# A change to a kernel

A Trainium2 kernel in raw Bass. Each change is traced through the code before it is run; then its result is given, and at the end why.

## The inputs

From the reference program:

~~~python
kernel_name = 'mk_hybrid_d1_jaxref_r8_52f1ac'
~~~

The reference program's inputs, by name, type and shape:

~~~text
L0_attn_a_x: float32 [1, 2048, 256]
L0_attn_a_Wq: float32 [256, 256]
L0_attn_a_bq: float32 [256]
L0_attn_a_Wk: float32 [64, 256]
L0_attn_a_bk: float32 [64]
L0_attn_a_Wv: float32 [64, 256]
L0_attn_a_bv: float32 [64]
L0_attn_a_Wo: float32 [256, 256]
L0_attn_a_bo: float32 [256]
L0_attn_b_Wq: float32 [256, 256]
L0_attn_b_Wk: float32 [256, 256]
L0_attn_b_Wv: float32 [256, 256]
L0_attn_b_Wo: float32 [256, 256]
L0_ffn_gate_W_packed: int32 [2048, 128]
L0_ffn_gate_scales: float32 [2048, 8]
L0_ffn_up_W_packed: int32 [2048, 128]
L0_ffn_up_scales: float32 [2048, 8]
L0_ffn_down_W_packed: int32 [256, 1024]
L0_ffn_down_scales: float32 [256, 64]
~~~

## The kernel

This version passes the check below. Parts that the changes do not touch are left out, as marked.

~~~python
from contextlib import ExitStack
import numpy as np
import concourse.bass as bass
from concourse import mybir
F32 = mybir.dt.float32
F32R = mybir.dt.float32r
I32 = mybir.dt.int32
BF16 = mybir.dt.bfloat16
ALU = mybir.AluOpType
ACT = mybir.ActivationFunctionType
AX = mybir.AxisListType
P = 128
S = 2048
D = 256
NB = S // P
KC = D // P
TW = 512
NT = S // TW
BT = TW // P
HD = 16
NHEAD = 16
GH = 4
NG = NHEAD // GH
QROWS = 3 * HD
HALF = 64
MAXROW = HALF - 1
MASKED = -1.0e30
F = 2048
NF = F // P
# ... lines 30 to 32 left out
VC = 32
WCH = 6 * P
class Tools:
    phases = 0
    whole = None
    def __init__(self, nc, ctx):
        self.nc, self.ctx = nc, ctx
        Tools.phases += 1
        self.at = Tools.phases
    def sb(self, name, shape, dt=F32):
        return self.ctx.enter_context(self.nc.sbuf_tensor(f"{name}_{self.at}", shape, dt))
    def ps(self, name, shape, dt=F32):
        return self.ctx.enter_context(self.nc.psum_tensor(f"{name}_{self.at}", shape, dt))
    def sem(self, name):
        return Tools.whole.enter_context(self.nc.semaphore(f"{name}_{self.at}"))
ONE = 1
# ... lines 49 to 57 stand in the diff
    pe.matmul(out, lh, rl, start=False, stop=False)
    return pe.matmul(out, lh, rh, start=False, stop=stop)
class Carve:
    def __init__(self, plain, rounded):
        self.regions, self.at = {False: plain, True: rounded}, {False: 0, True: 0}
    def take(self, shape, dt=F32):
        n, kind = 1, dt == F32R
        for d in shape:
            n *= d
        part = self.regions[kind][:, self.at[kind]:self.at[kind] + n]
        self.at[kind] += n
        if dt == I32:
            part = part.bitcast(dt)
        names = "abcd"[:len(shape)]
        sizes = {k: d for k, d in zip(names, shape)}
        return part if len(shape) == 1 else part.rearrange(f"p ({' '.join(names)}) -> p {' '.join(names)}", **sizes)
class Dequant:
    def __init__(self, t, carve, io, per):
        self.io, self.per = io, per
        NI = 3 * P
        self.pk = [carve.take((NI,), I32) for _ in range(2)]
        self.mg, self.sg = (carve.take((NI, 2), I32) for _ in range(2))
        self.r1, self.r2, self.mf, self.sf = (carve.take((NI * 2,)) for _ in range(4))
# ... lines 81 to 87 stand in the diff
        if j >= 2:
            sp.wait_ge(self.s_x, j - 1)
        for m, w in enumerate(("gate", "up")):
            sp.dma_start(self.pk[b][:, m * P:(m + 1) * P],
                         io[w].rearrange("(n p) k -> n p k", p=P)[bass.ds(n, 1), :, :].rearrange("o p k -> p (o k)")).then_inc(self.s_ld[b], 16)
        sp.dma_start(self.pk[b][:, 2 * P:3 * P].rearrange("p (h k) -> p h k", h=2),
                     io["down"].rearrange("(h p) k -> p h k", p=P)[:, :, bass.ds(n * 64, 64)]).then_inc(self.s_ld[b], 16)
    def unpack(self, dve, j):
# ... lines 96 to 101 left out
        op.then_inc(self.s_x, 1)
    def transpose(self, pe, j, part, out):
        pe.wait_ge(self.s_wv, j + 1)
        for c in range(3):
            at = (3 * part + c) * P
            last = pe.transpose(out[:, c * P:(c + 1) * P], self.wv[:, at:at + P], self.per["ident"][:, :])
        return last
# ... lines 109 to 115 stand in the diff
        for j in range(NF):
            n, b = j, j % 2
            done = [0]
            def step(op):
                op.then_inc(self.s_c, 1)
                done[0] += 1
                pool.wait_ge(self.s_c, n * CH + done[0])
# ... lines 123 to 139 left out
            pool.wait_ge(s_f, count(j))
            if j >= 2:
                pool.wait_ge(self.s_st[b], 16 * (j // 2))
            pool.tensor_copy(self.st[b][:, 0, :], self.wt[:, :]).then_inc(self.s_c, 1)
            pool.wait_ge(self.s_c, (n + 1) * CH)
            pool.tensor_tensor(self.st[b][:, 1, :], self.wt[:, :], self.st[b][:, 0, :].bitcast(F32),
                               ALU.subtract).then_inc(self.s_hl, 1)
# ... lines 147 to 158 stand in the diff
        self.sm = t.sb("ln_small", [P, 3, NB])
        self.s_c, self.s_xn, self.s_t, self.s_h, self.s_l = (t.sem(n) for n in ("ln_c", "ln_xn", "ln_t", "ln_h", "ln_l"))
    def stats(self, dve, tile):
        x, st, mv = self.per["x"], self.st, self.mv
        blocks = range(tile * BT, (tile + 1) * BT)
        done = tile * 14
        def chained(op, k):
            op.then_inc(self.s_c, 1)
            dve.wait_ge(self.s_c, done + k)
        for b in blocks:
            op = dve.bn_stats(st[:, b, :], x[:, b, :])
        chained(op, 1)
        for b in blocks:
            op = dve.bn_aggr(mv[:, b, :], st[:, b, :])
        chained(op, 2)
    def scales(self, dve, tile):
        mv, done = self.mv, tile * 14
        def chained(op, k):
            op.then_inc(self.s_c, 1)
            dve.wait_ge(self.s_c, done + k)
        c = slice(tile * BT, (tile + 1) * BT)
        ve, y, r = (self.sm[:, k, c] for k in range(3))
        chained(dve.tensor_scalar(ve, mv[:, c, 1], EPS, None, ALU.add), 3)
        chained(dve.tensor_scalar(r.bitcast(I32), ve.bitcast(I32), 1, None, ALU.logical_shift_right), 4)
        chained(dve.tensor_scalar(y.bitcast(I32), r.bitcast(I32), -1.0, float(0x5F375A00), ALU.mult, ALU.add), 5)
        for k in range(3):
            chained(dve.tensor_tensor(r, ve, y, ALU.mult), 6 + 3 * k)
            chained(dve.scalar_tensor_tensor(out=r, in0=r, scalar=-0.5, in1=y, op0=ALU.mult, op1=ALU.mult), 7 + 3 * k)
            chained(dve.scalar_tensor_tensor(out=y, in0=r, scalar=1.5, in1=y, op0=ALU.add, op1=ALU.mult), 8 + 3 * k)
    def norm(self, dve, tile):
        for b in range(BT):
            blk = tile * BT + b
            if tile:
                dve.wait_ge(self.s_t, blk - BT + 1)
            dve.tensor_scalar(self.xn[:, b, :], self.per["x"][:, blk, :], self.mv[:, blk, 0:1],
                              self.sm[:, 1, blk:blk + 1], ALU.subtract, ALU.mult).then_inc(self.s_xn, 1)
    def turn(self, pe, blk):
        pe.wait_ge(self.s_xn, blk + 1)
        n = len(self.slots)
        if blk >= n:
            pe.wait_ge(self.s_l, blk - n + 1)
        for k in range(KC):
# ... lines 201 to 207 stand in the diff
    def low(self, dve, blk):
# ... lines 209 to 216 stand in the diff
LEAD = 24
# ... lines 218 to 223 stand in the diff
    return [[("RL", t, f, 0)] for f in range(3)] if shared else [[("RL", t, f, a) for a in range(2)] for f in range(2)]
def attention_plan(extra):
    order = [(g, t) for g in range(NG) for t in (range(NT) if g % 2 == 0 else range(NT - 1, -1, -1))]
    pairs = [("M", g, t, qb, p, c) for g, t in order for qb in range(BT) for p in range(2) for c in range(t + 1)]
    first, ends, total = [], [], 0
# ... lines 229 to 232 left out
    def ahead(s):
# ... lines 234 to 236 left out
        for k in range(1, len(order) - 1):
            if first[k] <= s < first[k + 1] and (k < NT - 1 or k >= tail):
                start, end = ends[k] + (SLACK if k > 1 else 0), ends[k + 1] + SLACK
# ... lines 240 to 245 stand in the diff
    def pass_rows():
        for r in list(rows):
            r[1] -= 1
# ... lines 249 to 260 left out
    def opening(t, counts, beside=(), after_turn=()):
# ... lines 262 to 284 left out
    turned = {30: ("WL", 1), 36: ("W", 1), 42: ("WL", 2), 50: ("W", 2), 56: ("WL", 3), 64: ("W", 3)} if extra else {}
    late, due, s, step = [], [], 0, 0
    for g, t in order:
        for kb in range(BT * (t + 1)):
# ... lines 289 to 296 left out
            done = late.pop(0) if len(late) == LATE else None
            for h in range(GH):
                if done and h % 2 == 0:
                    at = done[2] - BT * done[1]
                    if at < 2 or h == (0 if at == BT - 1 else 2):
                        plan.append(("PV",) + done + (1 if at >= 2 else h // 2,))
# ... lines 303 to 315 stand in the diff
                    plan.append(x + (1 - h % 2,))
                    made += 1
                    if made % 2 == 0:
# ... lines 319 to 327 left out
            late.append((g, t, kb))
            step += 1
    for done in late:
# ... lines 331 to 337 stand in the diff
        self.shared = layer == "a"
        self.NKP = 1 if self.shared else 2
        self.VW = VC if self.shared else GH * VC
# ... lines 341 to 362 left out
class TileNorm:
    def __init__(self, t, per):
        self.per = per
# ... lines 366 to 368 left out
        self.s_c, self.s_xn = t.sem("ln_c"), t.sem("ln_xn")
# ... lines 370 to 374 left out
    def stats(self, dve, tile):
        x, st, mv = self.per["x"], self.st, self.mv
        blocks = range(tile * BT, (tile + 1) * BT)
        for b in blocks:
            op = dve.bn_stats(st[:, b, :], x[:, b, :])
        self.chained(dve, op)
        for b in blocks:
            op = dve.bn_aggr(mv[:, b, :], st[:, b, :])
        self.chained(dve, op)
    def scales(self, dve, tile, end):
        c = slice(tile * BT, end * BT)
        ve, y, r = (self.sm[:, k, c] for k in range(3))
        self.chained(dve, dve.tensor_scalar(ve, self.mv[:, c, 1], EPS, None, ALU.add))
        self.chained(dve, dve.tensor_scalar(r.bitcast(I32), ve.bitcast(I32), 1, None, ALU.logical_shift_right))
        self.chained(dve, dve.tensor_scalar(y.bitcast(I32), r.bitcast(I32), -1.0, float(0x5F375A00), ALU.mult, ALU.add))
        for k in range(3):
            self.chained(dve, dve.tensor_tensor(r, ve, y, ALU.mult))
            self.chained(dve, dve.scalar_tensor_tensor(out=r, in0=r, scalar=-0.5, in1=y, op0=ALU.mult, op1=ALU.mult))
            self.chained(dve, dve.scalar_tensor_tensor(out=y, in0=r, scalar=1.5, in1=y, op0=ALU.add, op1=ALU.mult))
    def norm(self, dve, out, blk):
        dve.tensor_scalar(out, self.per["x"][:, blk, :], self.mv[:, blk, 0:1],
                          self.sm[:, 1, blk:blk + 1], ALU.subtract, ALU.mult).then_inc(self.s_xn, 1)
def attention_block(nc, io, per, layer):
    rope = layer == "a"
    extra = rope
    with ExitStack() as ctx:
        t_ = Tools(nc, ctx)
        NPR = 4
# ... lines 403 to 411 stand in the diff
        shared, NKP = heads.shared, heads.NKP
        dq = Dequant(t_, late, io, per) if extra else None
        praw = t_.sb("probs", [P, NPR * GH * TW])
# ... lines 415 to 423 stand in the diff
        sel = early.take((4, P), F32R)
        vst = [early.take((BT, NV, VC)) for _ in range(2)]
# ... lines 426 to 436 left out
        ln = TileNorm(t_, per)
        ring = [t_.ps(f"ring{i}", [P, 2, TW]) for i in range(2)]
        ps_s = [t_.ps(f"ps_s{i}", [P, TW]) for i in range(NSB)]
        ps_o = t_.ps("ps_o", [P, TW])
# ... lines 441 to 447 stand in the diff
        s_row = [t_.sem(f"s_max_row{u}") for u in range(2)]
        s_h, s_hi, s_vz, s_v0 = (t_.sem(n) for n in ("s_high", "s_part_hi", "s_v_zero", "s_v_first"))
        s_out = [t_.sem(f"s_part_out{i}") for i in range(NST)]
        s_vd = [t_.sem(f"s_v_out{i}") for i in range(2)]
        if rope:
            s_m, s_id, s_wrot, s_add, s_lo = (t_.sem(n) for n in ("s_memset", "s_ident", "s_w_rot", "s_rope_sum", "s_part_lo"))
            s_wl = [t_.sem(f"s_w_in{i}") for i in range(2)]
            s_x = [t_.sem(f"s_x_in{i}") for i in range(NT)]
            s_bias, s_rope, s_later = t_.sem("s_bias_in"), t_.sem("s_rope_in"), t_.sem("s_scales_in")
            s_bs, s_ra = t_.sem("s_bias_sign"), t_.sem("s_rope_a")
        NF_T, N_OUT = 3 if rope else 2, 16 * 2
        order, plan = attention_plan(extra)
        rank = {x: k for k, x in enumerate(order)}
        def places(steps):
            return {y: n for n, y in enumerate(steps)}
        def second(y):
            return y[0] == "M" and (y[:6] in seen or seen.add(y[:6]))
# ... lines 465 to 474 stand in the diff
        half = [slice(HALF * h, HALF * (h + 1)) for h in range(2)]
        plain = [slice(HALF * h, HALF * h + MAXROW) for h in range(2)]
        shifted = half
        ident, above, below = per["half_ident"], per["above"], per["below"]
        w_groups = [(0, 3, 0), (3, 2, 3), (5, 4, 0), (9, 4, 4)]
        w_landed = [16 * 4, 16 * 2, 16 * 6, 16 * 10]
        def weights(g, part):
            first, n, at = w_groups[g]
            w = per["wt_a"] if first < 5 else per["wt_b"]
            return w[:, part, :, at * P:(at + n) * P].rearrange("p k (c n) -> p c k n", c=n)
        def weights_turned(g, slot):
            n = w_groups[g][1]
# ... lines 487 to 494 stand in the diff
            return slot[:, :, :].rearrange("p a n -> p (a n)")[:, b * VN:(b + 1) * VN]
        block = ctx.enter_context(nc.Block())
# ... lines 497 to 519 left out
        def _(sp):
# ... lines 521 to 542 left out
            def scratch(t, f):
# ... lines 544 to 548 left out
                for a, part in enumerate((hi, lo)):
                    if rope:
                        skip, count = (HD, 64) if f == 2 else (2 * HD, P)
# ... lines 552 to 557 left out
            for y in plan:
                if y[0] == "PJ":
                    scratch(y[1], y[2])
                elif y[0] == "VJ":
                    t = y[1]
                    sp.wait_ge(s_rd, ringed[y] + 1)
                    sp.dma_start(v_scr[t * BT:(t + 1) * BT, :, heads.VW:].rearrange("b p n -> p b n"),
# ... lines 565 to 572 stand in the diff
                elif y[0] == "LD":
                    _, g, k = y
                    if k == 0 and g == 1:
                        sp.wait_ge(heads.s_clr, heads.n_clear)
                        for t in range(NT):
                            written(sp, t)
                    elif k == 0:
# ... lines 580 to 585 stand in the diff
                    sp.wait_ge(s_e, scored[y] + 1)
# ... lines 587 to 594 stand in the diff
                n = ringed[y[:6]]
                if n >= 2:
                    pe.wait_ge(s_rd, n - 1)
                return ring[n % 2]
            def bank(y):
                n = scored[y]
                if n >= NSB:
# ... lines 602 to 608 stand in the diff
                for _ in range(n):
                    pe.matmul(out[:, 0:2 * P], ident[:, 0, :], ident[:, :, :].rearrange("p a n -> p (a n)"),
                              start=True, stop=True)
            beside = 0
            for y in plan:
                if y[0] == "F":
                    warm(y[1])
                elif y[0] == "FM":
                    beside = y[1]
# ... lines 618 to 720 left out
                elif y[0] == "PV":
                    _, g, t, kb, part = y
# ... lines 723 to 727 left out
                    for h in range(GH):
                        v = vg[g][:, kb, 0:VC] if shared else vg[g][:, kb, h * VC:(h + 1) * VC]
                        last = pe.matmul(ps_o[32 * h:32 * h + VC, c], v, pr[n % NPR][:, h, c],
# ... lines 731 to 736 stand in the diff
                    out = slot(y)
                    for b in range(BT):
                        last = pe.transpose(out[:, 0, b * P:(b + 1) * P], ot[:, b * P:(b + 1) * P], per["ident"][:, :])
                    last.then_inc(s_rf, 1)
        @block.scalar
        def _(act):
# ... lines 743 to 755 left out
                op.then_inc(s_wrot, 1)
            for y in plan:
# ... lines 758 to 763 stand in the diff
                    if rope and y[1] == 0:
                        rotated()
                elif y[0] == "PJ":
# ... lines 767 to 770 left out
                    if rope:
                        count = feats(y[2])[1]
# ... lines 773 to 812 left out
        def _(pool):
# ... lines 814 to 854 left out
                pool.tensor_tensor(pad[:, :], per["ident"][:, MAXROW:MAXROW + 1], per["ident"][:, P - 1:P], ALU.add).then_inc(s_pad, 1)
# ... lines 856 to 878 left out
            pool.wait_ge(s_rd, last_v)
            written(pool, NT - 2)
            written(pool, NT - 1)
            pool.wait_ge(s_e, laid_out(NT - 1))
            pool.wait_ge(s_v0, NT)
            heads.clear(pool, 1)
# ... lines 885 to 891 stand in the diff
                _, g, t, qb, p, c = y
                w = TW if c < t else (qb + 1) * P
                dve.tensor_reduce(mp[rank[y[1:3]] % 2][:, qb, 2 * p:2 * p + 2, c], ring[n % 2][:, :, 0:w], AX.X, ALU.max).then_inc(s_rd, 1)
# ... lines 895 to 929 left out
            for y in plan:
# ... lines 931 to 942 left out
                elif y[0] == "W":
                    dve.wait_ge(s_h, turned[y] + 1)
                    dve.tensor_tensor(weights(y[1], 1), weights_turned(y[1], ring[n % 2]), weights(y[1], 0).bitcast(F32),
                                      ALU.subtract).then_inc(s_rd, 1)
                elif y[0] == "TU":
# ... lines 948 to 953 stand in the diff
                    b = part_no(y) % NST
                    dve.wait_ge(s_hi, part_no(y) + 1)
                    dve.tensor_tensor(lo[b], ring[n % 2][:, :, :].rearrange("p a n -> p (a n)"), hi[b].bitcast(F32),
                                      ALU.subtract).then_inc(s_rd, 1)
# ... lines 958 to 974 left out
                elif y[0] == "M" and y in ends:
                    dve.wait_ge(s_rf, n + 1)
                    chunk_max(y[:6], n)
                    if y[3:6] == (BT - 1, 1, y[2]):
                        dve.wait_ge(s_rd, n + 1)
                        tile_max(y[1], y[2])
# ... lines 981 to 1041 stand in the diff
        t = Tools(nc, ctx)
        w = t.sb("w_mlp", [P, NF, 2, WCH], F32R)
        ps_g = [t.ps(f"ps_g{i}", [P, TW]) for i in range(2)]
        ps_u = [t.ps(f"ps_u{i}", [P, TW]) for i in range(2)]
        ps_d = t.ps("ps_d", [P, BT, D])
        ln = NormT(nc, t, per, [t.ps(f"ln_ps{i}", [P, KC, P]) for i in range(2)])
# ... lines 1048 to 1053 left out
        s_w = per["s_w"]
        s_gu, s_sq, s_arg, s_th, s_gl, s_i, s_ih, s_il, s_d, s_dx, s_out = (t.sem(n) for n in (
            "s_gu", "s_sq", "s_arg", "s_tanh", "s_gelu", "s_inter", "s_ih", "s_il", "s_down", "s_dx", "s_out"))
# ... lines 1057 to 1078 stand in the diff
                    pe.wait_ge(s_dx, ONE + i)
# ... lines 1080 to 1102 stand in the diff
                        down(i, n - LAG)
# ... lines 1104 to 1121 stand in the diff
                        act.wait_ge(s_th, ONE + i * NF + (n - 1))
                    act.activation(ta[n % 2][:, :], ps_g[n % 2][:, :], ACT.Square, scale=B ** 0.5).then_inc(s_sq, 1)
                for n in range(NF):
                    first(n)
                    act.wait_ge(s_arg, ONE + i * NF + (n + 1))
                    if not beside or n >= 2:
                        act.wait_ge(s_gl, ONE + i * NF + (n - 1))
                    act.activation(tb[n % 2][:, :], ta[n % 2][:, :], ACT.Tanh, scale=C).then_inc(s_th, 1)
                    if n:
                        third(i, n - 1)
# ... lines 1132 to 1165 stand in the diff
                    if not beside and n == LAG - 1:
                        add(i - 1)
                    dve.wait_ge(s_th, ONE + i * NF + (n + 1))
                    dve.scalar_tensor_tensor(out=tb[b][:, :], in0=tb[b][:, :], scalar=1.0, in1=ps_g[b][:, :],
                                             op0=ALU.add, op1=ALU.mult).then_inc(s_gl, 1)
                    dve.wait_ge(s_gl, ONE + i * NF + (n + 1))
                    if not beside or n >= 2:
                        dve.wait_ge(s_il, ONE + i * NF + (n - 1))
# ... lines 1174 to 1182 stand in the diff
        def _(pool):
            start_from_one(pool, [s_il])
            with pool.Fori(0, NT) as i:
                for n in range(NF):
                    pool.wait_ge(s_ih, ONE + i * NF + (n + 1))
                    pool.tensor_tensor(il[n % NI][:, :], ti[n % 2][:, :], ih[n % NI][:, :].bitcast(F32),
                                       ALU.subtract).then_inc(s_il, 1)
def attend(nc, io, per, layer):
# ... lines 1191 to 1197 stand in the diff
        Tools.whole = ctx
        t = Tools(nc, ctx)
# ... lines 1200 to 1205 stand in the diff
            "below": t.sb("mask_below", [P, 2, P], BF16),
            "q_scr": nc.dram_tensor("q_scr", (2, NHEAD * HD, S), F32, kind="Internal").ap(),
            "k_scr": nc.dram_tensor("k_scr", (2, NHEAD * HD, S), F32, kind="Internal").ap(),
# ... lines 1209 to 1215 stand in the diff
            per.update(wt_a=e.sb("w_t_a", [P, 2, KC, 5 * P], F32R), bo=e.sb("bo", [P, D]),
                       scales=e.sb("scales", [P, NF, 24]), consts=e.sb("consts", [P, 2]))
            attend(nc, io, per, "a")
# ... lines 1219 to 1233 left out
def kernel(**inputs):
# ... lines 1235 to 1237 left out
    arrays, io = {}, {}
    for key, a in [(k, inputs[n]) for k, n in _NAMES.items()] + list(shape_constants().items()):
        a = np.ascontiguousarray(a)
        arrays[f"in_{key}"] = a
        io[key] = nc.dram_tensor(f"in_{key}", a.shape, mybir.dt.from_np(a.dtype), kind="ExternalInput").ap()
# ... lines 1243 to 1246 left out
~~~

## The check

Each version is built for the chip and then run in the instruction-level simulator with its race detector on. The run must end, and the outputs must be finite and agree with the reference within bounds. A version can fail by a data race, a semaphore race, a deadlock, NaN or inf, wrong values, a read of memory that it has not written, or a refusal by the build. The simulator fills memory that was never written with NaN and refuses most reads of bytes that still belong to an earlier tile.

## Change 1, to the kernel above

~~~diff
--- before.py
+++ after.py
@@ -49,9 +49,6 @@
 def start_from_one(eng, sems):
     for sem in sems:
         eng.sem_inc(sem, ONE)
-def hold(eng, per, sem, value):
-    eng.wait_ge(sem, ONE + value)
-    eng.sem_inc(per["held"], 1)
 def split3(pe, out, lhs, rhs, start, stop):
     (lh, ll), (rh, rl) = lhs, rhs
     pe.matmul(out, ll, rh, start=start, stop=False)
@@ -81,7 +78,7 @@
         self.wv, self.wt = (carve.take((2 * NI,)) for _ in range(2))
         self.st = [carve.take((2, WCH), F32R) for _ in range(2)]
         self.s_ld = [t.sem(f"s_dq_ld{i}") for i in range(2)]
-        self.s_st = [t.sem(f"s_dq_st{i}") for i in range(2)]
+        self.s_st = per["s_st"] = [t.sem(f"s_dq_st{i}") for i in range(2)]
         self.s_x, self.s_c, self.s_wv, self.s_hl = (t.sem(n) for n in ("s_dq_x", "s_dq_c", "s_dq_wv", "s_dq_hl"))
     def load(self, sp, j):
         n, b, io = j, j % 2, self.io
@@ -109,7 +106,7 @@
     def fetch(self, act, j, part, src):
         act.wait_ge(self.s_hl, j)
         return act.activation(self.wt[:, part * WCH // 2:(part + 1) * WCH // 2], src[:, 0:WCH // 2], ACT.Copy)
-    def values(self, pool, s_f, count):
+    def values(self, pool, s_f, count, between):
         flat = lambda x: x[:, :, :].rearrange("p n k -> p (n k)")
         r1, r2, mf, sf = self.r1[:, :], self.r2[:, :], self.mf[:, :], self.sf[:, :]
         CH = 8
@@ -147,12 +144,11 @@
             pool.wait_ge(self.s_hl, n + 1)
             pool.dma_start(self.per["w_scr"][bass.ds(n, 1), :, :].rearrange("o p n -> p (o n)"),
                            self.st[b][:, :, :].bitcast(F32).rearrange("p a n -> p (a n)")).then_inc(self.s_st[b], 16)
-        for b in range(2):
-            pool.wait_ge(self.s_st[b], 16 * NF // 2)
+            between(j)
 class NormT:
     def __init__(self, nc, t, per, slots):
         self.nc, self.per, self.slots = nc, per, slots
-        self.xnt = t.sb("xnt", [P, 2, KC, S], F32R)
+        self.xnt = per["xnt"]
         self.xn = t.sb("xn", [P, BT, D])
         self.st = t.sb("ln_stats", [P, NB, 6])
         self.mv = t.sb("ln_meanvar", [P, NB, 2])
@@ -201,7 +197,7 @@
             op = pe.transpose(self.slots[blk % n][:, k, :], self.xn[:, blk % BT, k * P:(k + 1) * P], self.per["ident"][:, :])
         op.then_inc(self.s_t, 1)
     def part(self, hl, blk):
-        return self.xnt[:, hl, :, blk * P:(blk + 1) * P]
+        return self.xnt[:, hl, :, TW + blk * P:TW + (blk + 1) * P]
     def high(self, act, blk):
         act.wait_ge(self.s_t, blk + 1)
         act.activation(self.part(0, blk), self.slots[blk % len(self.slots)][:, :, :], ACT.Copy).then_inc(self.s_h, 1)
@@ -209,8 +205,8 @@
         dve.wait_ge(self.s_h, blk + 1)
         dve.tensor_tensor(self.part(1, blk), self.slots[blk % len(self.slots)][:, :, :], self.part(0, blk).bitcast(F32),
                           ALU.subtract).then_inc(self.s_l, 1)
-    def wait_tile(self, eng, tile):
-        eng.wait_ge(self.s_l, (tile + 1) * BT)
+    def wait_all(self, eng):
+        eng.wait_ge(self.s_l, NB - BT)
     def parts(self, k, cols):
         return self.xnt[:, 0, k, cols], self.xnt[:, 1, k, cols]
 SLACK = 14
@@ -218,6 +214,8 @@
 LOADS = 13
 WARM = {(0, 0): 8, (0, 1): 24}
 LATE = 2
+PRE = 2
+BO_AT = 4
 def projection(t, shared):
     return [("PJ", t, f) for f in range(3 if shared else 2)] + [("VJ", t)]
 def relayout(t, shared):
@@ -240,6 +238,9 @@
                 return min(total, start + (end - start) * (s - first[k]) // (first[k + 1] - first[k]))
         return min(total, max(e + SLACK - max(f - s, 0) for e, f in zip(ends, first)))
     plan, made, rows, turns = [], 0, [], []
+    def projected(t):
+        out = [("AT", t, 0), ("AT", t, 1), ("OP", t, 0), ("OP", t, 1)]
+        return out + [("MS", t), ("MN", t), ("MT", t)] if t == NT - 1 else out
     def after(x):
         if x[3:6] == (BT - 1, 1, x[2]):
             rows.append([("R", x[1], x[2]), 2 if x[1:3] == (0, 0) else 4])
@@ -303,13 +304,17 @@
                     if h:
                         pass_turns()
                     if h == 0 and at == BT - 1:
-                        turns.append([("O",) + done[:2], 3])
+                        turns.append([("O",) + done[:2], 3 if done[0] < NG - 1 else 1])
+                        if done[0] == NG - 1:
+                            turns += [[y, 2 + k] for k, y in enumerate(projected(done[1]))]
                 while rows and rows[0][0][1:] == (g, t):
                     pass_rows()
                 due += later.get(s, [])
                 if made % 2 == 0:
                     plan += due + [o for o, n in turns if n < 0]
                     due, turns = [], [o for o in turns if o[1] >= 0]
+                if (g, t, kb, h) == (NG - 1, NT - 2, 0, 0):
+                    plan += [("WP", n) for n in range(PRE)]
                 plan.append(("S", g, t, kb, h))
                 if made < ahead(s) or made % 2:
                     x = pairs[made // 2]
@@ -331,7 +336,9 @@
         for half in range(2):
             if half or done[2] - BT * done[1] < 2:
                 plan.append(("PV",) + done + (half,))
-    return order, plan + [o for o, _ in turns] + [("O",) + order[-1]]
+        plan += [o for o, _ in turns[:2]]
+        turns = turns[2:]
+    return order, plan + [o for o, _ in turns] + [("O",) + order[-1]] + projected(order[-1][1])
 class Heads:
     def __init__(self, t_, carves, per, layer):
         self.per, self.layer = per, layer
@@ -403,9 +410,10 @@
         NSB = 3
         NV = NG if rope else NHEAD
         VN = NV * HD
-        u_plain, r_plain = NB * (VC if rope else GH * VC), 8272 if rope else 5120
-        u_round, r_round = 2 * S + (S if rope else 2 * S), 9216 if rope else 8704
-        unit = [t_.sb("unit_plain", [P, u_plain]), t_.sb("unit_rounded", [P, u_round], F32R)]
+        u_plain, r_plain = NB * (VC if rope else GH * VC), 7424 if rope else 4096
+        r_round = 9216 if rope else 8704
+        xnt_ = per["xnt"]
+        unit = [t_.sb("unit_plain", [P, u_plain]), xnt_[:, :, :, :].rearrange("p a k s -> p (a k s)")]
         region = [t_.sb("region_plain", [P, r_plain]), t_.sb("region_rounded", [P, r_round], F32R)]
         early, late = Carve(*region), Carve(*region)
         heads = Heads(t_, [Carve(*unit), late], per, layer)
@@ -415,9 +423,9 @@
         probs = Carve(praw, None)
         pr = [probs.take((GH, TW)) for _ in range(NPR)]
         nat = Carve(praw, None).take((3, D))
-        nat_late = t_.sb("nat_late", [P, 4, D]) if rope else None
-        xnt = [early.take((2, KC, TW), F32R) for _ in range(2)]
-        xn = early.take((BT, D))
+        nat_late = t_.sb("nat_late", [P, 4, D])
+        xt = [early.take((2, KC, TW), F32R) for _ in range(2)]
+        xn = nat_late
         NST = 3 if rope else 2
         width_st = TW if rope else 2 * TW
         hi, lo = ([early.take((width_st,), F32R) for _ in range(NST)] for _ in range(2))
@@ -441,7 +449,7 @@
         qt, kt, vg = ([x[g % 2] for g in range(NG)] for x in (heads.qt, heads.kt, heads.vg))
         q_scr, k_scr, v_scr = per["q_scr"], per["k_scr"], per["v_scr_" + layer]
         x, wt = per["x"], per["wt_" + layer]
-        s_ld = t_.sem("s_group_in")
+        s_ld, s_bo = t_.sem("s_group_in"), t_.sem("s_bo_added")
         s_sel, s_pad = t_.sem("s_select"), t_.sem("s_key_pad")
         s_rf, s_rd, s_neg, s_s, s_e, s_pv, s_ot, s_rc = (t_.sem(n) for n in (
             "s_ring_full", "s_ring_done", "s_neg", "s_scores", "s_exp", "s_pv", "s_ot", "s_recip"))
@@ -465,10 +473,13 @@
         scored_kinds = ("S", "R", "T", "RL")
         seen = set()
         ends = places([y for y in plan if second(y)])
-        ringed = places(list(dict.fromkeys(y[:6] for y in plan if y[0] in ("M", "O", "W", "TU", "PJ", "VJ"))))
+        ringed = places(list(dict.fromkeys(y[:6] for y in plan if y[0] in ("M", "O", "W", "TU", "PJ", "VJ", "AT", "OP", "MT"))))
         scored, rows = places([y for y in plan if y[0] in scored_kinds]), places([y for y in plan if y[0] == "R"])
         pvs = places([y[:4] for y in plan if y[0] == "PV" and y[4] == 1])
-        turned = places([y for y in plan if y[0] in ("W", "TU")])
+        turned = places([y for y in plan if y[0] in ("W", "TU", "AT", "MT")])
+        att_halves = [y for y in plan if y[0] == "AT"]
+        out_of = {("OP",) + y[1:]: k for k, y in enumerate(att_halves)}
+        wo = 3 * P if rope else 6 * P
         last_v = ringed[("VJ", NT - 1)] + 1
         def part_no(y):
             return y[1] * NF_T + y[2]
@@ -487,8 +498,17 @@
             return slot[:, :, :].rearrange("p a n -> p (a n)")[:, 0:n * D].rearrange("p (c k n) -> p c k n", c=n, k=KC)
         def tile_turned(slot):
             return slot[:, :, :].rearrange("p a n -> p (a n)").rearrange("p (b k n) -> p b k n", b=BT, k=KC)
+        def half_turned(slot):
+            return slot[:, 0, :].rearrange("p (b k n) -> p b k n", b=BT // 2, k=KC)
+        def att_part(k, part):
+            at = TW + k % 2 * 2 * P
+            return xnt_[:, part, :, at:at + 2 * P]
+        def first_part(part):
+            return xnt_[:, part, :, 0:TW].rearrange("p k (b n) -> p b k n", b=BT)
+        def half_blocks(y):
+            return slice(y[1] * BT + y[2] * (BT // 2), y[1] * BT + (y[2] + 1) * (BT // 2))
         def tile_part(t, part):
-            return xnt[t % 2][:, part, :, :].rearrange("p k (b n) -> p b k n", b=BT)
+            return xt[t % 2][:, part, :, :].rearrange("p k (b n) -> p b k n", b=BT)
         def feats(f):
             return (f * P, 64 if f == 2 else P)
         def v_block(slot, b):
@@ -565,8 +585,7 @@
                                  vst[t % 2][:, :, heads.VW // VC:, :].rearrange("p b h d -> p b (h d)")).then_inc(s_vd[t % 2], 16)
                 elif y[0] == "WL":
                     g = y[1]
-                    if g > 1:
-                        sp.wait_ge(s_rf, ringed[("W", g - 1)] + 1)
+                    sp.wait_ge(s_rf, ringed[("W", g - 1) if g > 1 else ("TU", NT - 1)] + 1)
                     at, n, _ = w_groups[g]
                     for c in range(n):
                         sp.dma_start(nat_late[:, c, :], whole[at + c]).then_inc(s_wl[1], 16)
@@ -580,6 +599,14 @@
                         gone = order[(g - 1) * NT - 1]
                         sp.wait_ge(s_pv, pvs[("PV",) + gone + (BT * (gone[1] + 1) - 1,)] + 1)
                     heads.load(sp, g, k, s_ld)
+                elif y[0] == "WP":
+                    n = y[1]
+                    if n == 0:
+                        gone = order[(NG - 1) * NT - 1]
+                        sp.wait_ge(s_pv, pvs[("PV",) + gone + (BT * (gone[1] + 1) - 1,)] + 1)
+                    sp.wait_ge(per["s_st"][n], 16)
+                    sp.dma_start(xnt_[:, n, :, 2 * TW:2 * TW + WCH].bitcast(F32),
+                                 per["w_scr"][n, :, :].rearrange("p (a n) -> p a n", a=2)).then_inc(per["s_pre"], 16)
                 elif y[0] == "R":
                     _, g, t = y
                     k = rows[y]
@@ -587,8 +614,6 @@
                     for p in range(2):
                         sp.dma_start(qt[g][MAXROW:MAXROW + HALF + 1:HALF, p, t * TW:(t + 1) * TW].bitcast(F32),
                                      row[k % 2][2 * p:2 * p + 2, :].bitcast(F32)).then_inc(s_row[k % 2], 16)
-            if rope:
-                sp.wait_ge(s_later, 16 * 5)
         @block.tensor
         def _(pe):
             def slot(y):
@@ -602,7 +627,7 @@
                     pe.wait_ge(s_e, n - NSB + 1)
                 return ps_s[n % NSB]
             def parts(t, k, cols=slice(0, TW)):
-                return xnt[t % 2][:, 0, k, cols], xnt[t % 2][:, 1, k, cols]
+                return xt[t % 2][:, 0, k, cols], xt[t % 2][:, 1, k, cols]
             def columns(w, k, at, n):
                 return w[:, 0, k, at:at + n], w[:, 1, k, at:at + n]
             def warm(n, out=ps_o):
@@ -731,6 +756,32 @@
                                          start=kb == 0 and part == 0, stop=kb == BT * (t + 1) - 1)
                     if part:
                         last.then_inc(s_pv, 1)
+                elif y[0] == "AT":
+                    t, a = y[1:]
+                    if a == 0:
+                        pe.wait_ge(s_rd, ringed[("O", NG - 1, t)] + 1)
+                    out = half_turned(slot(y))
+                    for b, blk in enumerate(range(t * BT + a * (BT // 2), t * BT + (a + 1) * (BT // 2))):
+                        for k in range(KC):
+                            op = pe.transpose(out[:, b, k, :], per["att"][:, blk, k * P:(k + 1) * P], per["ident"][:, :])
+                    op.then_inc(s_rf, 1)
+                elif y[0] == "OP":
+                    n = out_of[y]
+                    pe.wait_ge(s_rd, ringed[("AT",) + y[1:]] + 1)
+                    out = slot(y)
+                    for b in range(BT // 2):
+                        c = slice(b * P, (b + 1) * P)
+                        for k in range(KC):
+                            op = split3(pe, out[:, 0, b * D:(b + 1) * D], (att_part(n, 0)[:, k, c], att_part(n, 1)[:, k, c]),
+                                        columns(wt, k, wo, D), k == 0, k == KC - 1)
+                    op.then_inc(s_rf, 1)
+                elif y[0] == "MT":
+                    out = tile_turned(slot(y))
+                    for b in range(BT):
+                        pe.wait_ge(ln.s_xn, NB + b + 1)
+                        for k in range(KC):
+                            op = pe.transpose(out[:, b, k, :], nat_late[:, b, k * P:(k + 1) * P], per["ident"][:, :])
+                    op.then_inc(s_rf, 1)
                 elif y[0] == "O":
                     _, g, t = y
                     pe.wait_ge(s_ot, rank[g, t] + 1)
@@ -758,6 +809,16 @@
                 if y[0] == "W":
                     act.wait_ge(s_rf, ringed[y] + 1)
                     act.activation(weights(y[1], 0), weights_turned(y[1], ring[ringed[y] % 2]), ACT.Copy).then_inc(s_h, 1)
+                elif y[0] == "AT":
+                    n = out_of[("OP",) + y[1:]]
+                    act.wait_ge(s_rf, ringed[y] + 1)
+                    if n >= 2:
+                        act.wait_ge(s_rf, ringed[("OP",) + att_halves[n - 2][1:]] + 1)
+                    act.activation(att_part(n, 0).rearrange("p k (b n) -> p b k n", b=BT // 2), half_turned(ring[ringed[y] % 2]),
+                                   ACT.Copy).then_inc(s_h, 1)
+                elif y[0] == "MT":
+                    act.wait_ge(s_rf, ringed[y] + 1)
+                    act.activation(first_part(0), tile_turned(ring[ringed[y] % 2]), ACT.Copy).then_inc(s_h, 1)
                 elif y[0] == "TU":
                     act.wait_ge(s_rf, ringed[y] + 1)
                     act.activation(tile_part(y[1], 0), tile_turned(ring[ringed[y] % 2]), ACT.Copy).then_inc(s_h, 1)
@@ -885,7 +946,14 @@
             if extra:
                 for j in range(2):
                     dq.load(pool, j)
-                dq.values(pool, s_e, lambda j: scored[("T", j, 1)] + 1)
+                def add_bias(j):
+                    t = j - BO_AT
+                    if 0 <= t < NT:
+                        xs = x[:, t * BT:(t + 1) * BT, :]
+                        pool.tensor_tensor(xs, xs, per["bo"][:, :].unsqueeze(1).to_broadcast([P, BT, D]), ALU.add).then_inc(s_bo, 1)
+                pool.wait_ge(s_later, 16 * 5)
+                pool.wait_ge(ln.s_xn, NB)
+                dq.values(pool, s_e, lambda j: scored[("T", j, 1)] + 1, add_bias)
         @block.vector
         def _(dve):
             def chunk_max(y, n):
@@ -948,6 +1016,30 @@
                     dve.wait_ge(s_h, turned[y] + 1)
                     dve.tensor_tensor(tile_part(y[1], 1), tile_turned(ring[n % 2]), tile_part(y[1], 0).bitcast(F32),
                                       ALU.subtract).then_inc(s_rd, 1)
+                elif y[0] == "AT":
+                    m = out_of[("OP",) + y[1:]]
+                    dve.wait_ge(s_h, turned[y] + 1)
+                    dve.tensor_tensor(att_part(m, 1).rearrange("p k (b n) -> p b k n", b=BT // 2), half_turned(ring[n % 2]),
+                                      att_part(m, 0).bitcast(F32).rearrange("p k (b n) -> p b k n", b=BT // 2),
+                                      ALU.subtract).then_inc(s_rd, 1)
+                elif y[0] == "OP":
+                    dve.wait_ge(s_rf, n + 1)
+                    if rope:
+                        dve.wait_ge(s_bo, NT)
+                    xs = x[:, half_blocks(y), :]
+                    dve.tensor_tensor(xs, xs, ring[n % 2][:, 0, :].rearrange("p (b d) -> p b d", d=D), ALU.add).then_inc(s_rd, 1)
+                elif y[0] == "MS":
+                    dve.wait_ge(s_rd, ringed[("OP", y[1], 1)] + 1)
+                    ln.stats(dve, y[1])
+                    ln.scales(dve, y[1], y[1] + 1)
+                elif y[0] == "MN":
+                    dve.wait_ge(s_rf, ringed[("W", 3) if rope else ("TU", NT - 1)] + 1)
+                    for b in range(BT):
+                        ln.norm(dve, nat_late[:, b, :], y[1] * BT + b)
+                elif y[0] == "MT":
+                    dve.wait_ge(s_h, turned[y] + 1)
+                    dve.tensor_tensor(first_part(1), tile_turned(ring[n % 2]), first_part(0).bitcast(F32),
+                                      ALU.subtract).then_inc(s_rd, 1)
                 elif y[0] == "PJ" and rope:
                     rope_parts(y)
                 elif y[0] == "PJ":
@@ -981,61 +1073,6 @@
                 elif y[0] == "O":
                     dve.wait_ge(s_rf, n + 1)
                     normalize(y[1], y[2], n)
-def output_phase(nc, io, per, layer):
-    wo = 3 * P if layer == "a" else 6 * P
-    with ExitStack() as ctx:
-        t = Tools(nc, ctx)
-        ps = [t.ps(f"at_ps{i}", [P, KC, P]) for i in range(2)]
-        po = [t.ps(f"o_ps{i}", [P, D]) for i in range(2)]
-        at = [t.sb(f"att_t{i}", [P, 2, KC, P], F32R) for i in range(2)]
-        s_t, s_h, s_l, s_o, s_x, s_b = (t.sem(n) for n in ("s_t", "s_h", "s_l", "s_o", "s_x", "s_b"))
-        att, x, wt = per["att"], per["x"], per["wt_" + layer]
-        block = ctx.enter_context(nc.Block())
-        @block.tensor
-        def _(pe):
-            def turn(b):
-                if b >= 2:
-                    pe.wait_ge(s_l, b - 1)
-                for k in range(KC):
-                    last = pe.transpose(ps[b % 2][:, k, :], att[:, b, k * P:(k + 1) * P], per["ident"][:, :])
-                last.then_inc(s_t, 1)
-            turn(0)
-            for b in range(NB):
-                if b + 1 < NB:
-                    turn(b + 1)
-                pe.wait_ge(s_l, b + 1)
-                if b >= 2:
-                    pe.wait_ge(s_x, b - 1)
-                for k in range(KC):
-                    a = at[b % 2]
-                    last = split3(pe, po[b % 2][:, :], (a[:, 0, k, :], a[:, 1, k, :]),
-                                  (wt[:, 0, k, wo:wo + D], wt[:, 1, k, wo:wo + D]), k == 0, k == KC - 1)
-                last.then_inc(s_o, 1)
-        @block.scalar
-        def _(act):
-            for b in range(NB):
-                act.wait_ge(s_t, b + 1)
-                if b >= 2:
-                    act.wait_ge(s_o, b - 1)
-                act.activation(at[b % 2][:, 0, :, :], ps[b % 2][:, :, :], ACT.Copy).then_inc(s_h, 1)
-        def add(dve, b):
-            dve.wait_ge(s_o, b + 1)
-            if layer == "a":
-                dve.wait_ge(s_b, b + 1)
-            dve.tensor_tensor(x[:, b, :], x[:, b, :], po[b % 2][:, :], ALU.add).then_inc(s_x, 1)
-        @block.vector
-        def _(dve):
-            for b in range(NB):
-                dve.wait_ge(s_h, b + 1)
-                dve.tensor_tensor(at[b % 2][:, 1, :, :], ps[b % 2][:, :, :], at[b % 2][:, 0, :, :].bitcast(F32),
-                                  ALU.subtract).then_inc(s_l, 1)
-                if b:
-                    add(dve, b - 1)
-            add(dve, NB - 1)
-        @block.gpsimd
-        def _(pool):
-            for b in range(NB if layer == "a" else 0):
-                pool.tensor_tensor(x[:, b, :], x[:, b, :], per["bo"][:, :], ALU.add).then_inc(s_b, 1)
 def mlp_phase(nc, io, per, store):
     LAG = 2
     with ExitStack() as ctx:
@@ -1057,22 +1094,26 @@
         block = ctx.enter_context(nc.Block())
         C = 0.7978845608028654
         B = 0.044715
+        tiles = [NT - 1] + list(range(NT - 1))
         @block.sync
         def _(sp):
-            for n in range(NF):
+            for b in range(2):
+                sp.wait_ge(per["s_st"][b], 16 * NF // 2)
+            for n in list(range(PRE, NF)) + list(range(PRE)):
                 sp.dma_start(w[:, n, :, :].bitcast(F32).rearrange("p a n -> p (a n)"), per["w_scr"][n, :, :]).then_inc(s_w[n], 16)
             if store:
                 ov = io["out"].rearrange("o (b p) d -> p (o b) d", p=P)
-                with sp.Fori(0, NT) as i:
-                    hold(sp, per, s_dx, i + 1)
-                    sp.dma_start(ov[:, bass.ds(i * BT, BT), :], per["x"][:, bass.ds(i * BT, BT), :]).then_inc(s_out, 16)
+                for i, at in enumerate(tiles):
+                    sp.wait_ge(s_dx, ONE + i + 1)
+                    sp.dma_start(ov[:, at * BT:(at + 1) * BT, :], per["x"][:, at * BT:(at + 1) * BT, :]).then_inc(s_out, 16)
                 sp.wait_ge(s_out, 16 * NT)
         @block.tensor
         def _(pe):
             start_from_one(pe, [s_gu, s_d])
-            for b in range(BT):
-                ln.turn(pe, b)
-            ln.wait_tile(pe, 0)
+            def weight(i, n, part, at):
+                if isinstance(i, int) and i == 0 and n < PRE:
+                    return ln.xnt[:, n, part, 2 * TW + at.start:2 * TW + at.stop]
+                return w[:, n, part, at]
             def down(i, n):
                 pe.wait_ge(s_il, ONE + i * NF + (n + 1))
                 if n == 0:
@@ -1080,23 +1121,25 @@
                 for b in range(BT):
                     c = slice(b * P, (b + 1) * P)
                     last = split3(pe, ps_d[:, b, :], (ih[n % NI][:, c], il[n % NI][:, c]),
-                                  (w[:, n, 0, 4 * P:6 * P], w[:, n, 1, 4 * P:6 * P]), n == 0 and b % 2 == 0,
+                                  (weight(i, n, 0, slice(4 * P, 6 * P)), weight(i, n, 1, slice(4 * P, 6 * P))), n == 0 and b % 2 == 0,
                                   n == NF - 1 and b % 2 == 1)
                 last.then_inc(s_d, 1)
             def tile(i):
-                beside = isinstance(i, int)
-                cols = slice(0, TW) if beside else bass.ds(i * TW, TW)
+                beside = isinstance(i, int) and i == 0
+                cols = slice(i * TW, (i + 1) * TW) if isinstance(i, int) else bass.ds(i * TW, TW)
                 for n in range(NF):
                     if beside and 3 <= n < 3 + NB - BT:
-                        ln.turn(pe, BT + n - 3)
-                    if beside:
+                        ln.turn(pe, n - 3)
+                    if beside and n < PRE:
+                        pe.wait_ge(per["s_pre"], 16 * (PRE * store + n + 1))
+                    elif beside:
                         pe.wait_ge(s_w[n], 32 if store else 16)
                     if not beside or n >= 2:
                         pe.wait_ge(s_i, ONE + i * NF + (n - 1))
                     for m, out in enumerate((ps_g[n % 2], ps_u[n % 2])):
                         for k in range(KC):
                             o = (2 * m + k) * P
-                            last = split3(pe, out[:, :], (w[:, n, 0, o:o + P], w[:, n, 1, o:o + P]),
+                            last = split3(pe, out[:, :], (weight(i, n, 0, slice(o, o + P)), weight(i, n, 1, slice(o, o + P))),
                                           ln.parts(k, cols), k == 0, k == KC - 1)
                     last.then_inc(s_gu, 1)
                     if n >= LAG:
@@ -1104,18 +1147,19 @@
                     elif not beside:
                         down(i - 1, NF + n - LAG)
             tile(0)
-            ln.wait_tile(pe, NT - 1)
-            with pe.Fori(1, NT) as i:
+            ln.wait_all(pe)
+            for n in range(PRE):
+                pe.wait_ge(s_w[n], 32 if store else 16)
+            tile(1)
+            with pe.Fori(2, NT) as i:
                 tile(i)
             for n in range(NF - LAG, NF):
                 down(NT - 1, n)
         @block.scalar
         def _(act):
             start_from_one(act, [s_sq, s_th, s_ih])
-            for b in range(BT):
-                ln.high(act, b)
             def tile(i):
-                beside = isinstance(i, int)
+                beside = isinstance(i, int) and i == 0
                 def first(n):
                     act.wait_ge(s_gu, ONE + i * NF + (n + 1))
                     if not beside or n >= 2:
@@ -1132,34 +1176,31 @@
                     elif not beside:
                         third(i - 1, NF - 1)
                     if beside and 3 <= n < 3 + NB - BT:
-                        ln.high(act, BT + n - 3)
+                        ln.high(act, n - 3)
             def third(i, n):
                 act.wait_ge(s_i, ONE + i * NF + (n + 1))
                 if not isinstance(i, int) or i or n >= NI:
                     act.wait_ge(s_d, ONE + i * NF + (n - NI + 1))
                 act.activation(ih[n % NI][:, :], ti[n % 2][:, :], ACT.Copy).then_inc(s_ih, 1)
             tile(0)
-            with act.Fori(1, NT) as i:
+            tile(1)
+            with act.Fori(2, NT) as i:
                 tile(i)
             third(NT - 1, NF - 1)
         @block.vector
         def _(dve):
             start_from_one(dve, [s_arg, s_gl, s_i, s_dx])
-            ln.stats(dve, 0)
-            ln.scales(dve, 0)
-            ln.norm(dve, 0)
-            for b in range(BT):
-                ln.low(dve, b)
             def add(i):
                 dve.wait_ge(s_d, ONE + i * NF + NF)
-                x = per["x"][:, bass.ds(i * BT, BT), :]
+                first = tiles[i] * BT if isinstance(i, int) else (i - 1) * BT
+                x = per["x"][:, bass.ds(first, BT), :]
                 dve.tensor_tensor(x, x, ps_d[:, :, :], ALU.add).then_inc(s_dx, 1)
             def tile(i):
-                beside = isinstance(i, int)
+                beside = isinstance(i, int) and i == 0
                 for n in range(NF):
                     b = n % 2
                     if beside and n % BT < 3 and n // BT + 1 < NT:
-                        (ln.stats, ln.scales, ln.norm)[n % BT](dve, n // BT + 1)
+                        (ln.stats, ln.scales, ln.norm)[n % BT](dve, n // BT)
                     dve.wait_ge(s_sq, ONE + i * NF + (n + 1))
                     dve.scalar_tensor_tensor(out=ta[b][:, :], in0=ta[b][:, :], scalar=1.0, in1=ps_g[b][:, :],
                                              op0=ALU.add, op1=ALU.mult).then_inc(s_arg, 1)
@@ -1174,9 +1215,10 @@
                     dve.scalar_tensor_tensor(out=ti[b][:, :], in0=ps_u[b][:, :], scalar=0.5, in1=tb[b][:, :],
                                              op0=ALU.mult, op1=ALU.mult).then_inc(s_i, 1)
                     if beside and 3 <= n < 3 + NB - BT:
-                        ln.low(dve, BT + n - 3)
+                        ln.low(dve, n - 3)
             tile(0)
-            with dve.Fori(1, NT) as i:
+            tile(1)
+            with dve.Fori(2, NT) as i:
                 tile(i)
             add(NT - 1)
         @block.gpsimd
@@ -1191,7 +1233,6 @@
     with ExitStack() as ctx:
         per["att"] = Tools(nc, ctx).sb("attended", [P, NB, D])
         attention_block(nc, io, per, layer)
-        output_phase(nc, io, per, layer)
 def build(nc, io):
     Tools.phases = 0
     with ExitStack() as ctx:
@@ -1200,6 +1241,7 @@
         per = {
             "x": t.sb("x", [P, NB, D]),
             "wt_b": t.sb("w_t_b", [P, 2, KC, 8 * P], F32R),
+            "xnt": t.sb("xnt", [P, 2, KC, S], F32R),
             "ident": t.sb("ident", [P, P]),
             "half_ident": t.sb("half_ident", [P, 2, P], BF16),
             "above": t.sb("mask_above", [P, 2, P], BF16),
@@ -1209,7 +1251,7 @@
             "v_scr_a": nc.dram_tensor("v_scr_a", (NB, P, NG * VC), F32, kind="Internal").ap(),
             "v_scr_b": nc.dram_tensor("v_scr_b", (NB, P, NHEAD * VC), F32, kind="Internal").ap(),
             "w_scr": nc.dram_tensor("w_scr", (NF, P, 2 * WCH), F32, kind="Internal").ap(),
-            "held": t.sem("s_held"), "s_w": [t.sem(f"s_w{n}") for n in range(NF)],
+            "s_pre": t.sem("s_w_first"), "s_w": [t.sem(f"s_w{n}") for n in range(NF)],
         }
         with ExitStack() as first:
             e = Tools(nc, first)
~~~

### Trace

1. The hunks, in order:
- `hold` goes. `s_st` is published in `per`. `values` gains `between` and loses its final waits on `s_st`.
- `NormT` uses the shared `xnt` shifted by `TW`; `wait_all` expects `NB - BT`.
- The plan gains `AT`, `OP`, `MS`, `MN`, `MT`, `WP`, and the tail flush changes.
- The plain region shrinks in both layers. The rounded unit becomes `xnt_`. `xn` becomes `nat_late`, also in layer b.
- New semaphores are `s_bo` and `s_pre`; `ringed` and `turned` gain kinds.
- `WL` gets a wait for g = 1. `WP` loads two weight rows. SP's final `s_later` wait goes.
- PE, ACT, DVE and Pool gain branches for the new kinds and `add_bias`. `output_phase` goes.
- The MLP takes tiles in the order 3, 0, 1, 2, unrolls trip 1, and reads rows 0 and 1 from `xnt` in trip 0.

2. Region sizes. Layer a `late` plain: Dequant takes 768 + 1536 + 3072 + 1536 = 6912 words, and a V group adds 16·32 = 512, giving 7424, exactly `r_plain`. `early` loses `xn` (1024): 8272 − 1024 = 7248, which fits. In layer b 5120 − 1024 = 4096, which fits. `xnt` holds 2·2·2048 = 8192 words, at least the old 6144 or 8192. The full SBUF total cannot be formed, because some allocations are left out.

3. Who still uses `xnt` when the new writers arrive? Even groups live in the unit and group 3 in `late`, by the carve pair and the g % 2 indexing. `AT` writes columns 512..1023, `MT` 0..511, `WP` 1024..1791. `WP` waits on `s_pv` for `order[11]` = (2,3), the last tile of group 2. The `AT` copies follow PE transposes issued after O(3,3); matmuls complete in program order, so group 2's PE reads are over. The three column ranges are disjoint. Closed.

4. `AT`/`OP` by hand. `att_halves` 0 and 1 use columns 512..767 and 768..1023; number 2 reuses the first. ACT waits `s_rf` for the `OP` of n − 2, so the overwrite is ordered. The DVE low part waits `s_h` of the same `AT`, and PE's `OP` waits `s_rd` of that `AT`. `half_turned` is 2·2·128 = 512 fp32, one bank. `OP` puts two 256-column groups into one bank; the second start clears bits but not data, and the first group has already finished, so its sums survive, as the Trainium skill's PSUM page states. Closed.

5. Bias and `x`. Pool waits `s_later` 80 and `ln.s_xn` ≥ 16, so `bo` has landed and the early norms have read `x`. It adds at j = 4..7, with `s_bo` reaching 4; DVE waits `s_bo` ≥ `NT` before its add. Could this deadlock? It would need T(7) to come after the first `OP` in the plan. `OP` starts in group 3, the last quarter of the steps; the T placement is left out, and no printed line shows a cycle.

6. `nat_late` as `xn`. `WL` g = 1 waits for the `TU` of tile 3 to have been transposed, and `MN` waits on `W` 3 (or `TU` 3 in b). PE's `MT` waits `ln.s_xn` at 16 + b + 1. `MS` waits `s_rd` of `OP` (3,1), the second half of tile 3. Closed.

7. Removed waits: `values` no longer waits for the last store DMAs from `st`. Who overwrites `st`? From the end of the base buffers: `wt_a` 10240, `bo` 1024, `scales` 1536, `consts` 8, `att` 16384, `unit_plain` 2048, regions 29696 + 36864, total 97800 bytes. `w_mlp` is 16·2·768·4 = 98304 bytes. If allocation is in stack order, with nothing unseen between, only `w_mlp` lies over `st`, and SP waits `s_st` ≥ 128 on both parities before filling it. That wait also orders the `w_scr` reads.

8. MLP trips. Trip 0 uses columns 0..511 (tile 3) and adds into blocks 12..15. Trip 1 adds into blocks 0..3 through `tiles[1]`. The loop calls `add(i - 1)` with first = (i − 2)·4, which is 0 for i = 2. `add(3)` goes to block 8. The stores use the same list. Norms run at n = 0..2, 4..6, 8..10 for tiles 0..2, and turns at n = 3..14 for blocks 0..11; norm of block 4 needs `s_t` ≥ 1, given at n = 3. `s_l` ends at 12 = `NB - BT`. Closed.

9. Do normalized blocks overwrite the preloaded rows too early? Block 4 lands at column 1024 at n = 7. `down(0, 1)` runs at n = 3 on PE, and `turn(4)` is later on PE, so `s_t` ≥ 5 implies those reads are done. Closed.

10. Arrival of the preloaded rows. `WP` 0 and `WP` 1 are SP DMAs, both ending `.then_inc(per["s_pre"], 16)`. Between them SP waits only `per["s_st"][1]` ≥ 16, a Pool store; nothing waits for the first load. PE waits `per["s_pre"], 16 * (PRE * store + n + 1)`: layer a n = 0 wants 16 and n = 1 wants 32; layer b 48 and 64. Does 16 mean row 0 has landed? Total available is 32 from two unordered sources. The Trainium skill's DMA page says completion is not FIFO per issuing engine, and that two DMAs in flight on one semaphore let a wait pass on the other's increments. So 16 can be met by row 1 alone or by a mixture, while PE then reads row 0 at `xnt_[:, 0, :, 1024:1792]`.

11. Does something else order both loads before that wait? The loads are issued at (3, 2, 0, 0), long before the MLP, so the values will normally be right. But no engine waits on `s_pre` before PE does, and no printed line shows the block's end draining DMAs; the old code put explicit waits on `s_st` and `s_later` there. Contrast also `s_w[n]`, one semaphore per row, and `s_x_in`, one per tile. The n = 0 wait is not closed. The n = 1 wait asks for the full 32 and is sound.

12. `s_st` as read by SP: `s_st[0]` ≥ 16 can only be store 0, because Pool waits 16·(j // 2) before reusing a parity. Sound. In layer b it stays at 128.

13. Weighing. Buffer reuse, ring order and tile permutation close on printed lines. What remains is the intermediate `s_pre` wait, met by either of two DMAs in flight, in both layers and on every schedule as far as ordering goes. The forecast is a semaphore race reported there. The doubt is whether the detector treats two loads of one queue as ordered.

Verdict before the run: it fails with a semaphore race (chance of passing: 37 in 100).

### Result

The version failed with a semaphore race.

~~~text
SemaphoreRace: PE (I-9554) waits for semaphore $100 s_w_first_1 >= 16, which can be met by SP (I-225) (incremented it to 16) and also by SP (I-227) (incremented it to 32): on hardware the wait may pass after either.
~~~

## Trying a fix

Step 10 found this fault. `s_w_first_1` is `s_pre`; the refused 16 is PE's layer a wait at n = 0, and I-225 and I-227 are the SP loads of `WP` 0 and `WP` 1, reaching 16 and 32. PE must wait for the full count.

~~~diff
--- before.py
+++ after.py
@@ -1132,5 +1132,5 @@
                         ln.turn(pe, n - 3)
                     if beside and n < PRE:
-                        pe.wait_ge(per["s_pre"], 16 * (PRE * store + n + 1))
+                        pe.wait_ge(per["s_pre"], 16 * PRE * (store + 1))
                     elif beside:
                         pe.wait_ge(s_w[n], 32 if store else 16)
~~~

The waits become 32 in layer a and 64 in layer b, each the sum of all loads issued so far, so no partial count can pass. Layer b's `WP` loads follow a PE `s_pv` step, after layer a's wait. No deadlock arises, because both loads precede the MLP, and no space or semaphore is added. The remaining risk is a second fault hidden behind this one, in the left-out lines or the new MLP order. Chance of passing: 77 in 100.

The patched version passed the check.

The pass confirms the fault: at 32 and 64 each wait counts both rows' loads. The patch cures it with more order than needed, since row 0's matmuls now also wait for row 1's load; that overlap is given up. "PE must wait for the full count" is too strong: `s_pre` could be one semaphore per row, as `s_w[n]` is. The patched version was not run on a chip.

## Why change 1 failed

The rule for a wait on at least a count, when the increments are those of DMAs in flight: an increment that it does not count is safe only if ordered after the wait or after the counted increments. Row 1's load was ordered after neither. Before the change every row had its own `s_w[n]`.

By the Trainium skill's DMA page a chip is exposed too. The loads are issued long before the read, so stale data would likely be rare (not run).

The trace in hindsight. Steps 10 and 11 decided it: an intermediate count, and no other wait that closes it.

One side claim is false. Step 8: "Trip 1 adds into blocks 0..3 through `tiles[1]`". The unrolled `tile(1)` calls `add(0)`, which uses `tiles[0]`. Trip 1's result is added by the loop's `add(i - 1)` at i = 2, through the `(i - 1) * BT` branch; the blocks, 0..3, are right.

Step 2's V group and step 3's carve pairing rest on left-out `Heads` lines. Step 5's T placement and step 7's stack order are also unseen. So step 13 says too much with "Buffer reuse, ring order and tile permutation close on printed lines": the buffer reuse rests partly on lines that are left out.

The result settles step 13's doubt: the detector does not treat these two loads from SP as ordered. The patched version's pass leaves no failure from the doubts in steps 5 and 7 under this check.

To carry over. When a change prefetches several buffers with DMAs that share one semaphore, check every wait below the full count: unless each load that the wait does not count is ordered after that wait, or after the loads that it counts have landed, it does not show which one has landed.
